# A change to a kernel

A Trainium2 kernel in raw Bass. Each change is traced through the code before it is run; then its result is given, and at the end why.

## The inputs

The reference program's inputs, by name, type and shape:

~~~text
L0_attn_x: float32 [2, 2048, 128]
L0_attn_Wq: float32 [8, 128, 128]
L0_attn_bq: float32 [8, 128]
L0_attn_Wk: float32 [8, 128, 128]
L0_attn_bk: float32 [8, 128]
L0_attn_Wv: float32 [8, 128, 128]
L0_attn_bv: float32 [8, 128]
L0_attn_Wo: float32 [8, 128, 128]
L0_attn_bo: float32 [8, 128]
L0_attn_ln1_s: float32 [8, 128]
L0_attn_ln1_b: float32 [8, 128]
L0_attn_Wf1: float32 [8, 128, 512]
L0_attn_bf1: float32 [8, 512]
L0_attn_Wf2: float32 [8, 512, 128]
L0_attn_bf2: float32 [8, 128]
L0_attn_ln2_s: float32 [8, 128]
L0_attn_ln2_b: float32 [8, 128]
L0_ffn_Wr: float32 [128, 8]
L0_ffn_W1: float32 [8, 128, 512]
L0_ffn_b1: float32 [8, 512]
L0_ffn_W2: float32 [8, 512, 128]
L0_ffn_b2: float32 [8, 128]
~~~

## The kernel

This version passes the check below. Parts that the changes do not touch are left out, as marked.

~~~python
import concourse.bass as bass
from concourse import mybir
from contextlib import ExitStack
L, D, F, E = 8, 128, 512, 8
T, P = 4096, 128
SEQ_TILES = 4
TS = 512
TILES = T // TS
STEPS = L * TILES
TT = T // P
MT = TT + E - 1
MTP = MT + 1
FC = F // P
EPS_LN, EPS_IN, EPS_Z = 1e-6, 1e-5, 1e-6
CQ, CK, CV, CF1 = 0, D, 2 * D, 3 * D
SCOLS = 3 * D + F
CO, CF2, CP = 0, D, D + F
BQ, BK, BV, BO, S1C, B1C, BF2, S2C, B2C, BF1 = range(10)
WCOLS = CP + 9 + FC
PAIRS = MTP // 2
MCOLS = 2 * F + FC
def build(nc, x, spack, wpack, wr, mpack, b2, out):
    f32, f32r, bf16, i32, u32 = mybir.dt.float32, mybir.dt.float32r, mybir.dt.bfloat16, mybir.dt.int32, mybir.dt.uint32
    ALU, ACT, AX = mybir.AluOpType, mybir.ActivationFunctionType, mybir.AxisListType
    ctx = ExitStack()
    with ctx:
        def sb(name, shape, dt=f32):
            return ctx.enter_context(nc.sbuf_tensor(name, shape, dt))
        def sem(name):
            return ctx.enter_context(nc.semaphore(name))
        xs = nc.dram_tensor("moe_in", (MTP * P, D), f32, kind="Internal").ap()
        ys = nc.dram_tensor("moe_out", (MTP * P, D), f32, kind="Internal").ap()
        x0 = sb("x0", [P, TT, D])
        xT = sb("xT", [P, T])
        w = sb("w", [P, 2, WCOLS])
        wst = sb("wst", [P, SCOLS])
        wh = sb("wh", [P, 2, SCOLS], f32r)
        wl = sb("wl", [P, 2, SCOLS], f32r)
        xh = sb("xh", [P, TS], f32r)
        xl = sb("xl", [P, TS], f32r)
        x1h = sb("x1h", [P, TS], f32r)
        x1l = sb("x1l", [P, TS], f32r)
        ident = sb("ident", [P, P])
        qz = sb("qz", [P, TILES, TS])
        mq = sb("mq", [P, 4, TS])
        kvz = sb("kvz", [P, 8, TS])
        kz, vz = kvz[:, 0:4, :], kvz[:, 4:8, :]
        xg = kvz[:, :, :].rearrange("p (t a) (b d) -> p (t a b) d", a=1, d=D)
        mk = sb("mk", [P, 4, TS])
# ... lines 50 to 53 left out
        ybuf = sb("ybuf", [P, 2, TS])
        nbuf = sb("nbuf", [P, 2, TS])
        x1 = sb("x1", [P, 2, TS])
        st = sb("st", [P, 2, 4, 6])
        ag = sb("ag", [P, 2, 4, 2])
# ... lines 59 to 62 left out
        kvp = sb("kvp", [P, TILES])
        ks = sb("ks", [P, 2, 6])
        nwo = sb("nwo", [P, 2, D])
        bo2 = sb("bo2", [P, 2])
# ... lines 67 to 94 left out
        ones_r = sb("ones_r", [1, P])
        wm = sb("wm", [P, 2, MCOLS])
        b2r = sb("b2r", [1, 2, D])
        mx = sb("mx", [P, 2, D])
        mxT = sb("mxT", [P, 2, D])
        mh = sb("mh", [P, 2, FC, P])
        my = sb("my", [P, 2, D])
        res = qz[:, 0:4, :].rearrange("p g (a d) -> p g a d", d=D)
        zero = nbuf[:, 0, :]
        B = [ctx.enter_context(nc.psum_tensor(f"bank{i}", [P, TS], f32)) for i in range(8)]
        QKV, OB, O2, TOK, FEAT, HB = B[0:2], B[2], B[3], B[4], B[5], B[6:8]
        in_x, in_w, in_r = [sem(f"in_x{i}") for i in range(4)], [sem(f"in_w{i}") for i in range(2)], sem("in_r")
        in_s, wh_d, wl_d, xh_d, xl_d, x1h_d, x1l_d = (sem(n) for n in ("in_s", "wh_d", "wl_d", "xh_d", "xl_d", "x1h_d", "x1l_d"))
        consts = sem("consts")
        st0_d, ag0_d, ve0_d, rs0_d, xn_d = sem("st0_d"), sem("ag0_d"), sem("ve0_d"), sem("rs0_d"), sem("xn_d")
        xn_T, xT_d, logits_d, rchain, rexp = sem("xn_T"), sem("xT_d"), sem("logits_d"), sem("rchain"), sem("rexp")
        rdiff, onehot_d, counts_d, slots_d, expid_d = sem("rdiff"), sem("onehot_d"), sem("counts_d"), sem("slots_d"), sem("expid_d")
        zeroed, scattered, gathered = sem("zeroed"), sem("scattered"), sem("gathered")
        m_w = [sem(f"m_w{i}") for i in range(2)]
        m_T, m_xT, m_f1, m_h, m_f2, m_y, m_st = sem("m_T"), sem("m_xT"), sem("m_f1"), sem("m_h"), sem("m_f2"), sem("m_y"), sem("m_st")
        qkv_mm, qkv_ev, min_d, exp_d = sem("qkv_mm"), sem("qkv_ev"), sem("min_d"), sem("exp_d")
        K_d, KV_d, Q_d, cchain, coef_d, nwo_d, bo_mm, bo_d = (sem(n) for n in
            ("K_d", "KV_d", "Q_d", "cchain", "coef_d", "nwo_d", "bo_mm", "bo_d"))
        ln_d, s_d, eq_d = sem("ln_d"), sem("s_d"), sem("eq_d")
        o_mm, o_gelu, h_mm, h_gelu, f2_mm, f2_gelu = (sem(n) for n in ("o_mm", "o_gelu", "h_mm", "h_gelu", "f2_mm", "f2_gelu"))
        y_d, tok_d, bn_d, ag_d, ve_d, rs_d, nrm_d, feat_d, xo_d = ([sem(f"{n}{i}") for i in (1, 2)] for n in
            ("y_d", "tok_d", "bn_d", "ag_d", "ve_d", "rs_d", "nrm_d", "feat_d", "xo_d"))
        fin_T, fin_r1, fin_r2, fin_st = sem("fin_T"), sem("fin_r1"), sem("fin_r2"), [sem(f"fin_st{i}") for i in range(4)]
        block = ctx.enter_context(nc.Block())
        LOOP = range(2, 50)
        def steps(eng, step, first=-6):
            for j in range(first, LOOP.start):
                step(j, lambda k: 0)
            with eng.Fori(0, len(LOOP) // 16, 1) as turn:
                scaled = {k: eng.snap(turn * int(16 * k)) for k in (0.125, 0.25, 5 / 16, 1, 1.25, 2, 3, 4, 5, 15)}
                n = scaled.get
                for j in range(LOOP.start, LOOP.start + 16):
                    step(j, n)
            for j in range(LOOP.stop, STEPS + 2):
                step(j, lambda k: 0)
        def ok(i):
            return 0 <= i < STEPS
        def pair(j):
            if j == 0:
                return 0
            if j < LOOP.stop:
                k = (j - LOOP.start) % 16
                return 1 + 5 * ((j - LOOP.start) // 16) + (0, 2, 6, 8, 12).index(k) if j > 0 and k in (0, 2, 6, 8, 12) else None
            p = 1 + 5 * (len(LOOP) // 16) + (j - LOOP.stop) // 2
            return p if j % 2 == 0 and p < PAIRS else None
        def tile_of(i):
            return slice(i % TILES * TS, (i % TILES + 1) * TS)
        def lay(i):
            return i // TILES % 2
        def vec(i, c):
            return w[:, lay(i), CP + c:CP + c + 1]
        def seq(i):
            return i // SEQ_TILES % 2
        def nseq(i, n):
            return n(0.25) + i // SEQ_TILES + 1
        @block.sync
        def _(eng):
            for c in range(4):
                eng.dma_start(x0[:, 8 * c:8 * c + 8, :],
                              x[c * 1024:(c + 1) * 1024, :].rearrange("(a p) d -> p a d", p=P)).then_inc(in_x[c], 16)
            eng.dma_start(wrs[:, :], wr).then_inc(in_r, 16)
            eng.dma_start(wst[:, :], spack[0, :, :]).then_inc(in_s, 16)
            for m in range(2):
                eng.dma_start(w[:, m, :], wpack[m, :, :]).then_inc(in_w[m], 16)
            eng.wait_ge(consts, 1)
            xz = xs.rearrange("(p a) d -> p (a d)", p=P)
            for c in range(MTP * D // TS):
                eng.dma_start(xz[:, c * TS:(c + 1) * TS], zero).then_inc(zeroed, 16)
            def split_weights(m):
                eng.wait_ge(wl_d, m)
                eng.dma_start(wst[:, :], spack[bass.ds(m, 1), :, :].rearrange("l p c -> p (l c)")).then_inc(in_s, 16)
            def load_experts(row):
                for i in range(2):
                    ex = eng.value_load(exi[0:1, bass.ds(row + i, 1)], min_val=0, max_val=E - 1)
                    eng.dma_start(wm[:, i, :], mpack[bass.ds(ex, 1), :, :].rearrange("e p c -> p (e c)")).then_inc(m_w[i], 16)
                    eng.dma_start(b2r[0:1, i, :], b2[bass.ds(ex, 1), :]).then_inc(m_w[i], 16)
                    eng.dma_start(mx[:, i, :], xs[bass.ds((row + i) * P, P), :]).then_inc(m_w[i], 16)
            def step(j, n):
                if j == -1:
                    eng.wait_ge(expid_d, 1)
                    eng.wait_ge(scattered, 16 * TT)
                    load_experts(0)
                if j % TILES == TILES - 1 and 0 < (j + 9) // TILES < L:
                    split_weights(n(0.125) + (j + 9) // TILES)
                if (j + 7) % TILES == 0 and (j + 7) // TILES < L:
                    m = (j + 7) // TILES
                    if m >= 2:
                        eng.wait_ge(xo_d[1], n(1) + j - 1)
                        eng.dma_start(w[:, m % 2, :], wpack[bass.ds(n(0.125) + m, 1), :, :].rearrange("l p c -> p (l c)")).then_inc(in_w[m % 2], 16)
                p = pair(j)
                if p is not None:
                    eng.wait_ge(m_f2, n(5 / 16) + p + 1)
                    if p + 1 < PAIRS:
                        load_experts(n(5 / 16) * 2 + 2 * (p + 1))
                    eng.wait_ge(m_y, n(5 / 16) + p + 1)
                    eng.dma_start(ys[bass.ds((n(5 / 16) + p) * (2 * P), 2 * P), :].rearrange("(i p) d -> p i d", i=2), my[:, :, :]).then_inc(m_st, 16)
            steps(eng, step, first=-7)
            ov = out.rearrange("(g a p) d -> g p a d", p=P, a=4)
            for g in range(TILES):
                eng.wait_ge(fin_r2, 4 * (g + 1))
                eng.dma_start(ov[g], res[:, g % 4, :, :]).then_inc(fin_st[g % 4], 16)
            for g in range(4):
                eng.wait_ge(fin_st[g], 16 * TILES // 4)
        @block.gpsimd
        def _(eng):
            eng.memset(zero, 0.0).then_inc(consts, 1)
            eng.memset(ident[:, :], 0.0).then_inc(consts, 1)
            eng.memset(mhalf[:, :], -0.5).then_inc(consts, 1)
            eng.memset(epst[:, :], EPS_LN).then_inc(consts, 1)
            eng.memset(one[:, :], 1.0).then_inc(consts, 1)
            eng.memset(onesb[:, :], 1.0).then_inc(consts, 1)
            eng.memset(onest[:, :], 1.0).then_inc(consts, 1)
            eng.memset(ones_r[:, :], 1.0).then_inc(consts, 1)
            eng.iota(w8[:, :], [[-1, E]], base=E, channel_multiplier=0, allow_small_or_imprecise_dtypes=True).then_inc(consts, 1)
            eng.iota(tix[:, :], [[1, MTP]], base=0, channel_multiplier=0, allow_small_or_imprecise_dtypes=True).then_inc(consts, 1)
            eng.wait_ge(consts, 10)
            eng.affine_select(out=ident[:, :], in_=ident[:, :], compare_op=ALU.not_equal, fill=1.0,
                              base=0, pattern=[[-1, P]], channel_multiplier=1).then_inc(consts, 1)
            eng.affine_select(out=tri[:, :], in_=onesb[:, :], compare_op=ALU.is_gt, fill=0.0,
                              base=0, pattern=[[1, P]], channel_multiplier=-1).then_inc(consts, 1)
            eng.wait_ge(ag0_d, 1)
            eng.tensor_scalar(rs0[:, 0, :], ag0[:, :, 1], EPS_IN, 1.0, ALU.add, ALU.mult).then_inc(ve0_d, 1)
            eng.wait_ge(ve0_d, 1)
            eng.tensor_tensor(out=rs0[:, 1, :], in0=rs0[:, 0, :], in1=mhalf[:, :], op=ALU.pow).then_inc(rs0_d, 1)
            eng.wait_ge(slots_d, 1)
            eng.wait_ge(zeroed, 16 * (MTP * D // TS))
            for t in range(TT):
                eng.indirect_dma_start(xs, bass.IndirectOffsetOnAxis(ap=slot[:, t:t + 1], axis=0),
                                       xn[:, t, :], None).then_inc(scattered, 16)
            def norm_root(g, i, n):
                eng.wait_ge(ag_d[i], n(1) + g + 1)
                eng.tensor_tensor(out=ve[:, i, :], in0=ag[:, i, :, 1], in1=epst[:, :], op=ALU.add).then_inc(ve_d[i], 1)
                eng.wait_ge(ve_d[i], n(1) + g + 1)
                eng.tensor_tensor(out=rstd[:, i, :], in0=ve[:, i, :], in1=mhalf[:, 0:4], op=ALU.pow).then_inc(rs_d[i], 1)
            def lower(low, whole, high):
                return eng.tensor_tensor(out=low, in0=whole, in1=high.bitcast(f32), op=ALU.subtract)
            def step(j, n):
                a = j + 6
                if ok(a) and a % TILES == 0:
                    eng.wait_ge(wh_d, n(0.125) + a // TILES + 1)
                    lower(wl[:, lay(a), :], wst[:, :], wh[:, lay(a), :]).then_inc(wl_d, 1)
                if ok(j):
                    norm_root(j, 0, n)
                if ok(a):
                    eng.wait_ge(xh_d, n(1) + a + 1)
                    lower(xl[:, :], xT[:, tile_of(a)], xh[:, :]).then_inc(xl_d, 1)
                if ok(j):
                    eng.wait_ge(x1h_d, n(1) + j + 1)
                    lower(x1l[:, :], x1[:, j % 2, :], x1h[:, :]).then_inc(x1l_d, 1)
                if ok(j - 1):
                    norm_root(j - 1, 1, n)
                if j == 60:
                    eng.wait_ge(m_st, 16 * PAIRS)
                    eng.wait_ge(KV_d, STEPS)
                    for t in range(TT):
                        eng.indirect_dma_start(xg[:, t, :], None, ys,
                                               bass.IndirectOffsetOnAxis(ap=slot[:, t:t + 1], axis=0)).then_inc(gathered, 16)
            steps(eng, step)
        @block.scalar
        def _(eng):
# ... lines 260 to 264 left out
            def expert_gelus(p, n):
                nc.scalar.preload_act_table_set("gelu_and_others")
                for i in range(2):
                    eng.wait_ge(m_f1, n(5 / 16) * 2 + 2 * p + i + 1)
                    for f in range(FC):
                        last = eng.activation(mh[:, i, f, :], HB[i][:, f * P:(f + 1) * P], ACT.Gelu,
                                              bias=wm[:, i, 2 * F + f:2 * F + f + 1])
                    last.then_inc(m_h, 1)
                nc.scalar.preload_act_table_set("gelu_apprx_tanh_and_others")
            def step(j, n):
                if ok(j):
                    eng.wait_ge(o_mm, n(1) + j + 1)
                    eng.activation(OB[:, :], OB[:, :], ACT.Gelu_apprx_tanh, bias=bo2[:, seq(j):seq(j) + 1]).then_inc(o_gelu, 1)
                if ok(j - 1):
                    for f in range(FC):
                        eng.wait_ge(h_mm, n(4) + 4 * (j - 1) + f + 1)
                        eng.activation(hb[:, f, :], HB[f % 2][:, :], ACT.Gelu_apprx_tanh, bias=vec(j - 1, BF1 + f)).then_inc(h_gelu, 1)
                if ok(j - 2):
                    eng.wait_ge(feat_d[1], n(1) + j - 1)
                    eng.activation(xT[:, tile_of(j - 2)], FEAT[:, :], ACT.Identity, scale=vec(j - 2, S2C), bias=vec(j - 2, B2C)).then_inc(xo_d[1], 1)
                if j % 2:
                    window(j, n)
                if pair(j) is not None:
                    expert_gelus(pair(j), n)
                if ok(j - 1):
                    eng.wait_ge(f2_mm, n(1) + j)
                    eng.activation(O2[:, :], O2[:, :], ACT.Gelu_apprx_tanh, bias=vec(j - 1, BF2)).then_inc(f2_gelu, 1)
                if ok(j):
                    eng.wait_ge(feat_d[0], n(1) + j + 1)
                    eng.activation(x1[:, j % 2, :], FEAT[:, :], ACT.Identity, scale=vec(j, S1C), bias=vec(j, B1C)).then_inc(xo_d[0], 1)
                a = j + 6
                if ok(a):
                    if a >= 4:
                        eng.wait_ge(KV_d, n(1) + a - 3)
                        eng.wait_ge(Q_d, n(1) + a - 3)
                    for c, (dst, b) in enumerate(((kz[:, a % 4, :], BK), (qz[:, a % TILES, :], BQ), (vz[:, a % 4, :], BV))):
                        if j % 2 == 0 or c == 2:
                            eng.wait_ge(qkv_mm, n(3) + 3 * a + c + 1)
                            if c == 2:
                                eng.wait_ge(qkv_ev, n(3) + 3 * a + 2)
                            eng.activation(dst, QKV[(3 * a + c) % 2][:, :], ACT.Identity, bias=vec(a, b)).then_inc(qkv_ev, 1)
            def window(j, n):
                ap = [a for a in (j + 4, j + 5) if ok(a)]
                sp = [g for g in (j + 1, j + 2) if ok(g)]
                if ap or sp:
                    nc.scalar.preload_act_table_set("natural_log_exp_and_others")
                for a in ap:
                    eng.wait_ge(min_d, n(2) + 2 * a + 2)
                    eng.activation(mk[:, a % 4, :], mk[:, a % 4, :], ACT.Exp).then_inc(exp_d, 1)
                    eng.activation(mq[:, a % 4, :], mq[:, a % 4, :], ACT.Exp).then_inc(exp_d, 1)
                for g in sp:
                    eng.wait_ge(Q_d, n(1) + g + 1)
                    if j == -1 and g == 0:
                        eng.wait_ge(scattered, 16 * TT)
                    if g % SEQ_TILES == 0:
                        eng.wait_ge(coef_d, nseq(g, n))
                    eng.activation(sz[:, g % 4, :], qz[:, g % TILES, :], ACT.Ln, scale=ks[:, seq(g), 2:3], bias=one[:, 0:1]).then_inc(ln_d, 1)
                for g in sp:
                    eng.wait_ge(ln_d, n(1) + g + 1)
                    eng.activation(sz[:, g % 4, :], sz[:, g % 4, :], ACT.Exp, scale=-1.0).then_inc(s_d, 1)
                if ap or sp:
                    nc.scalar.preload_act_table_set("gelu_apprx_tanh_and_others")
            steps(eng, step)
        @block.vector
        def _(eng):
# ... lines 330 to 341 left out
            def link(ins):
                chain[0] += 1
                ins.then_inc(rchain, 1)
                eng.wait_ge(rchain, chain[0])
# ... lines 346 to 379 left out
                link(eng.scalar_tensor_tensor(out=exf[:, :], in0=tix[:, :], scalar=ntf[0:1, 3, e:e + 1],
                                              in1=exf[:, :], op0=ALU.is_ge, op1=ALU.add))
            eng.tensor_copy(exi[:, :], exf[:, :]).then_inc(expid_d, 1)
            def upper(high, whole):
                return eng.tensor_copy(high, whole)
            def add(g, i, n):
                if i == 0:
                    eng.wait_ge(o_gelu, n(1) + g + 1)
                    eng.tensor_tensor(out=ybuf[:, 0, :], in0=OB[:, :], in1=xT[:, tile_of(g)], op=ALU.add).then_inc(y_d[0], 1)
                else:
                    eng.wait_ge(f2_gelu, n(1) + g + 1)
                    eng.tensor_tensor(out=ybuf[:, 1, :], in0=O2[:, :], in1=x1[:, g % 2, :], op=ALU.add).then_inc(y_d[1], 1)
            def moments(g, i, n):
                eng.wait_ge(tok_d[i], n(1) + g + 1)
                for c in range(4):
                    last = eng.bn_stats(st[:, i, c, :], TOK[:, c * P:(c + 1) * P])
                last.then_inc(bn_d[i], 1)
                eng.wait_ge(in_x[0], 16)
                eng.wait_ge(bn_d[i], n(1) + g + 1)
                for c in range(4):
                    last = eng.bn_aggr(ag[:, i, c, :], st[:, i, c, :])
                last.then_inc(ag_d[i], 1)
            def scale(g, i, n):
                eng.wait_ge(rs_d[i], n(1) + g + 1)
                for c in range(4):
                    last = eng.tensor_scalar(nbuf[:, i, c * P:(c + 1) * P], TOK[:, c * P:(c + 1) * P], ag[:, i, c, 0:1],
                                             rstd[:, i, c:c + 1], ALU.subtract, ALU.mult)
                last.then_inc(nrm_d[i], 1)
            def sums(a, n):
                eng.wait_ge(exp_d, n(2) + 2 * a + 2)
                eng.scalar_tensor_tensor(out=mk[:, a % 4, :], in0=kz[:, a % 4, :], scalar=1.0, in1=mk[:, a % 4, :],
                                         op0=ALU.add, op1=ALU.max, accum_out=kp[:, a % TILES:a % TILES + 1]).then_inc(K_d, 1)
                eng.tensor_scalar(mq[:, a % 4, :], mq[:, a % 4, :], -1.0, 1.0, ALU.add, ALU.add).then_inc(eq_d, 1)
                eng.wait_ge(eq_d, n(1) + a + 1)
                eng.scalar_tensor_tensor(out=qz[:, a % TILES, :], in0=qz[:, a % TILES, :], scalar=1.0, in1=mq[:, a % 4, :],
                                         op0=ALU.add, op1=ALU.max).then_inc(Q_d, 1)
                eng.wait_ge(K_d, n(1) + a + 1)
                eng.wait_ge(qkv_ev, n(3) + 3 * a + 3)
                eng.scalar_tensor_tensor(out=vz[:, a % 4, :], in0=vz[:, a % 4, :], scalar=1.0, in1=mk[:, a % 4, :],
                                         op0=ALU.mult, op1=ALU.mult, accum_out=kvp[:, a % TILES:a % TILES + 1]).then_inc(KV_d, 1)
            def coefficients(a, n):
                s = seq(a)
                first = a % TILES - 3
                def nth(k):
                    return n(1.25) + 5 * (a // SEQ_TILES) + k
                eng.wait_ge(KV_d, n(1) + a + 1)
                eng.tensor_reduce(ks[:, s, 0:1], kp[:, first:first + 4], AX.X, ALU.add).then_inc(cchain, 1)
                eng.tensor_reduce(ks[:, s, 1:2], kvp[:, first:first + 4], AX.X, ALU.add).then_inc(cchain, 1)
                eng.wait_ge(cchain, nth(2))
                eng.tensor_scalar(ks[:, s, 2:3], ks[:, s, 0:1], 1.0 / EPS_Z, None, ALU.mult).then_inc(coef_d, 1)
                eng.tensor_scalar(ks[:, s, 3:4], ks[:, s, 0:1], 1e-30, None, ALU.max).then_inc(cchain, 1)
                eng.wait_ge(cchain, nth(3))
                eng.reciprocal(ks[:, s, 4:5], ks[:, s, 3:4]).then_inc(cchain, 1)
                eng.wait_ge(cchain, nth(4))
                eng.tensor_tensor(out=ks[:, s, 5:6], in0=ks[:, s, 1:2], in1=ks[:, s, 4:5], op=ALU.mult).then_inc(cchain, 1)
                eng.wait_ge(cchain, nth(5))
                eng.tensor_scalar(nwo[:, s, :], w[:, lay(a), CO:CO + D], ks[:, s, 5:6], -1.0, ALU.mult, ALU.mult).then_inc(nwo_d, 1)
            def step(j, n):
                a, p, g = j + 6, pair(j), j + 1
                if ok(a) and a % TILES == 0:
                    eng.wait_ge(in_s, n(2) + 2 * a + 16)
                    upper(wh[:, lay(a), :], wst[:, :]).then_inc(wh_d, 1)
                if ok(j):
                    add(j, 0, n)
                    moments(j, 0, n)
                if p is not None:
                    eng.wait_ge(m_T, n(5 / 16) + p + 1)
                    eng.tensor_copy(mxT[:, :, :], OB[:, 0:2 * P].rearrange("p (i t) -> p i t", i=2)).then_inc(m_xT, 1)
                if ok(a):
                    if a >= TILES:
                        eng.wait_ge(xo_d[1], n(1) + a - TILES + 1)
                    else:
                        eng.wait_ge(xT_d, a + 1)
                    if a >= 1:
                        eng.wait_ge(qkv_mm, n(3) + 3 * a)
                    upper(xh[:, :], xT[:, tile_of(a)]).then_inc(xh_d, 1)
                if ok(j):
                    if j == 0:
                        eng.wait_ge(zeroed, 16 * (MTP * D // TS))
                    scale(j, 0, n)
                if j % 2:
                    for b in (j + 4, j + 5):
                        if ok(b):
                            sums(b, n)
                            if b % SEQ_TILES == 3:
                                coefficients(b, n)
                if ok(a) and j % 2:
                    for c, (dst, b) in enumerate(((kz[:, a % 4, :], BK), (qz[:, a % TILES, :], BQ))):
                        eng.wait_ge(qkv_mm, n(3) + 3 * a + c + 1)
                        eng.tensor_scalar(dst, QKV[(3 * a + c) % 2][:, :], vec(a, b), None, ALU.add).then_inc(qkv_ev, 1)
                if ok(j - 1):
                    add(j - 1, 1, n)
                if ok(j):
                    eng.wait_ge(xo_d[0], n(1) + j + 1)
                    upper(x1h[:, :], x1[:, j % 2, :]).then_inc(x1h_d, 1)
                if p is not None:
                    eng.wait_ge(m_f2, n(5 / 16) + p + 1)
                    if p >= 1:
                        eng.wait_ge(m_st, n(5) + 16 * p)
                    eng.tensor_copy(my[:, :, :], OB[:, 0:2 * D].rearrange("p (i d) -> p i d", i=2)).then_inc(m_y, 1)
                if ok(g) and g % SEQ_TILES == 0:
                    eng.wait_ge(bo_mm, nseq(g, n))
                    eng.tensor_scalar(bo2[:, seq(g):seq(g) + 1], OB[:, 0:1], vec(g, BO), None, ALU.add).then_inc(bo_d, 1)
                if ok(a):
                    eng.wait_ge(qkv_ev, n(3) + 3 * a + 1)
                    eng.tensor_scalar(mk[:, a % 4, :], kz[:, a % 4, :], 0.0, None, ALU.min).then_inc(min_d, 1)
                    eng.wait_ge(qkv_ev, n(3) + 3 * a + 2)
                    eng.tensor_scalar(mq[:, a % 4, :], qz[:, a % TILES, :], 0.0, None, ALU.min).then_inc(min_d, 1)
                if ok(j - 1):
                    moments(j - 1, 1, n)
                    scale(j - 1, 1, n)
            steps(eng, step)
            for g in range(TILES):
                eng.wait_ge(fin_T, 4 * (g + 1))
# ... lines 494 to 505 left out
        def _(eng):
# ... lines 507 to 522 left out
            def W(i, c, width=D):
                return w[:, lay(i), c:c + width]
            def to_tokens(g, i, n):
                eng.wait_ge(y_d[i], n(1) + g + 1)
                if i == 0 and g >= 2:
                    eng.wait_ge(nrm_d[1], n(1) + g - 1)
                if i == 1 and g + 1 < STEPS:
                    eng.wait_ge(nrm_d[0], n(1) + g + 2)
                for c in range(4):
                    last = eng.transpose(TOK[:, c * P:(c + 1) * P], ybuf[:, i, c * P:(c + 1) * P], ident[:, :])
                last.then_inc(tok_d[i], 1)
            def to_features(g, i, n):
                eng.wait_ge(nrm_d[i], n(1) + g + 1)
                if i == 0 and g >= 2:
                    eng.wait_ge(xo_d[1], n(1) + g - 1)
                if i == 1:
                    eng.wait_ge(xo_d[0], n(1) + (g + 2 if g + 1 < STEPS else g + 1))
                for c in range(4):
                    last = eng.transpose(FEAT[:, c * P:(c + 1) * P], nbuf[:, i, c * P:(c + 1) * P], ident[:, :])
                last.then_inc(feat_d[i], 1)
            def split_product(out, i, c, high, low):
                eng.matmul(out, wh[:, lay(i), c:c + P], high, start=True, stop=False)
                eng.matmul(out, wh[:, lay(i), c:c + P], low, start=False, stop=False)
                return eng.matmul(out, wl[:, lay(i), c:c + P], high, start=False, stop=True)
            def expert_rows(p, n):
                for i in range(2):
                    eng.wait_ge(m_w[i], n(15) + 48 * p + 48)
                if p >= 1:
                    eng.wait_ge(m_y, n(5 / 16) + p)
                for i in range(2):
                    last = eng.transpose(OB[:, i * P:(i + 1) * P], mx[:, i, :], ident[:, :])
                last.then_inc(m_T, 1)
            def expert_up(p, n):
                eng.wait_ge(m_xT, n(5 / 16) + p + 1)
                for i in range(2):
                    for f in range(FC):
                        last = eng.matmul(HB[i][:, f * P:(f + 1) * P], wm[:, i, f * P:(f + 1) * P], mxT[:, i, :],
                                          start=True, stop=True)
                    last.then_inc(m_f1, 1)
            def expert_down(p, n):
                for i in range(2):
                    eng.wait_ge(m_h, n(5 / 16) * 2 + 2 * p + i + 1)
                    for f in range(FC):
                        eng.matmul(OB[:, i * D:(i + 1) * D], mh[:, i, f, :], wm[:, i, F + f * D:F + (f + 1) * D],
                                   start=(f == 0), stop=False)
                    last = eng.matmul(OB[:, i * D:(i + 1) * D], ones_r[:, :], b2r[:, i, :], start=False, stop=True)
                last.then_inc(m_f2, 1)
            def project(a, c, n):
                if a % TILES == 0 and c == 0:
                    eng.wait_ge(in_w[lay(a)], n(1) + a // (2 * TILES) * 16 + 16)
                    eng.wait_ge(wl_d, n(0.125) + a // TILES + 1)
                if c == 0:
                    eng.wait_ge(xl_d, n(1) + a + 1)
                if 3 * a + c >= 2:
                    eng.wait_ge(qkv_ev, n(3) + 3 * a + c - 1)
                split_product(QKV[(3 * a + c) % 2][:, :], a, (CK, CQ, CV)[c], xh[:, :], xl[:, :]).then_inc(qkv_mm, 1)
            def step(j, n):
                if ok(j):
                    eng.wait_ge(s_d, n(1) + j + 1)
                    if j % SEQ_TILES == 0:
                        eng.wait_ge(nwo_d, nseq(j, n))
                        eng.wait_ge(bo_d, nseq(j, n))
                    if j >= 1:
                        eng.wait_ge(y_d[0], n(1) + j)
                    eng.matmul(OB[:, :], nwo[:, seq(j), :], sz[:, j % 4, :], start=True, stop=True).then_inc(o_mm, 1)
                if ok(j - 1):
                    g = j - 1
                    eng.wait_ge(x1l_d, n(1) + g + 1)
                    for f in range(FC):
                        if 4 * g + f >= 2:
                            eng.wait_ge(h_gelu, n(4) + 4 * g + f - 1)
                        split_product(HB[f % 2][:, :], g, CF1 + f * P, x1h[:, :], x1l[:, :]).then_inc(h_mm, 1)
                if ok(j):
                    to_tokens(j, 0, n)
                if ok(j - 2):
                    to_features(j - 2, 1, n)
                p = pair(j)
                if p is not None:
                    expert_rows(p, n)
                if ok(j - 1):
                    if g >= 1:
                        eng.wait_ge(y_d[1], n(1) + g)
                    for f in range(FC):
                        if f == 2 and p is not None:
                            eng.wait_ge(h_gelu, n(4) + 4 * g + FC)
                            expert_up(p, n)
                        eng.wait_ge(h_gelu, n(4) + 4 * g + f + 1)
                        last = eng.matmul(O2[:, :], W(g, CF2 + f * D), hb[:, f, :], start=(f == 0), stop=(f == FC - 1))
                    last.then_inc(f2_mm, 1)
                elif p is not None:
                    expert_up(p, n)
                if ok(j):
                    to_features(j, 0, n)
                a = j + 6
                if ok(a):
                    project(a, 0, n)
                    project(a, 1, n)
                if p is not None:
                    expert_down(p, n)
                g = j + 1
                if p is not None:
                    eng.wait_ge(m_y, n(5 / 16) + p + 1)
                if ok(g) and g % SEQ_TILES == 0:
                    eng.wait_ge(nwo_d, nseq(g, n))
                    if j >= 0:
                        eng.wait_ge(y_d[0], n(1) + j + 1)
                    eng.matmul(OB[:, 0:1], W(g, CO), ks[:, seq(g), 5:6], start=True, stop=True).then_inc(bo_mm, 1)
                if ok(j - 1):
                    to_tokens(j - 1, 1, n)
                if ok(a):
                    project(a, 2, n)
            steps(eng, step)
            for g in range(TILES):
                eng.wait_ge(xo_d[1], STEPS - TILES + g + 1)
# ... lines 637 to 640 left out
def kernel(**inputs):
# ... lines 642 to 658 left out
    args = [nc.dram_tensor(n, v.shape, mb.dt.from_np(v.dtype), kind="ExternalInput").ap() for n, v in arrays.items()]
    o = nc.dram_tensor("out", (T, D), mb.dt.float32, kind="ExternalOutput").ap()
# ... lines 661 to 664 left out
~~~

## The check

Each version is built for the chip and then run in the instruction-level simulator with its race detector on. The run must end, and the outputs must be finite and agree with the reference within bounds. A version can fail by a data race, a semaphore race, a deadlock, NaN or inf, wrong values, a read of memory that it has not written, or a refusal by the build. The simulator fills memory that was never written with NaN and refuses most reads of bytes that still belong to an earlier tile.

## Change 1, to the kernel above

~~~diff
--- before.py
+++ after.py
@@ -41,6 +41,7 @@
         x1h = sb("x1h", [P, TS], f32r)
         x1l = sb("x1l", [P, TS], f32r)
         ident = sb("ident", [P, P])
+        nil = sb("nil", [P, SCOLS])
         qz = sb("qz", [P, TILES, TS])
         mq = sb("mq", [P, 4, TS])
         kvz = sb("kvz", [P, 8, TS])
@@ -100,9 +101,9 @@
         mh = sb("mh", [P, 2, FC, P])
         my = sb("my", [P, 2, D])
         res = qz[:, 0:4, :].rearrange("p g (a d) -> p g a d", d=D)
-        zero = nbuf[:, 0, :]
+        zero = nil[:, 0:TS]
         B = [ctx.enter_context(nc.psum_tensor(f"bank{i}", [P, TS], f32)) for i in range(8)]
-        QKV, OB, O2, TOK, FEAT, HB = B[0:2], B[2], B[3], B[4], B[5], B[6:8]
+        QKV, OB, O2, TOK, HB = B[0:2], B[2], B[3], B[4:6], B[6:8]
         in_x, in_w, in_r = [sem(f"in_x{i}") for i in range(4)], [sem(f"in_w{i}") for i in range(2)], sem("in_r")
         in_s, wh_d, wl_d, xh_d, xl_d, x1h_d, x1l_d = (sem(n) for n in ("in_s", "wh_d", "wl_d", "xh_d", "xl_d", "x1h_d", "x1l_d"))
         consts = sem("consts")
@@ -202,7 +203,7 @@
                 eng.wait_ge(fin_st[g], 16 * TILES // 4)
         @block.gpsimd
         def _(eng):
-            eng.memset(zero, 0.0).then_inc(consts, 1)
+            eng.memset(nil[:, :], 0.0).then_inc(consts, 1)
             eng.memset(ident[:, :], 0.0).then_inc(consts, 1)
             eng.memset(mhalf[:, :], -0.5).then_inc(consts, 1)
             eng.memset(epst[:, :], EPS_LN).then_inc(consts, 1)
@@ -231,23 +232,30 @@
                 eng.tensor_tensor(out=ve[:, i, :], in0=ag[:, i, :, 1], in1=epst[:, :], op=ALU.add).then_inc(ve_d[i], 1)
                 eng.wait_ge(ve_d[i], n(1) + g + 1)
                 eng.tensor_tensor(out=rstd[:, i, :], in0=ve[:, i, :], in1=mhalf[:, 0:4], op=ALU.pow).then_inc(rs_d[i], 1)
-            def lower(low, whole, high):
-                return eng.tensor_tensor(out=low, in0=whole, in1=high.bitcast(f32), op=ALU.subtract)
+            def split(high, low, whole, count, high_sem, low_sem):
+                eng.tensor_tensor(out=high, in0=whole, in1=nil[:, 0:whole.shape[1]], op=ALU.add).then_inc(high_sem, 1)
+                eng.wait_ge(high_sem, count)
+                eng.tensor_tensor(out=low, in0=whole, in1=high.bitcast(f32), op=ALU.subtract).then_inc(low_sem, 1)
             def step(j, n):
                 a = j + 6
                 if ok(a) and a % TILES == 0:
-                    eng.wait_ge(wh_d, n(0.125) + a // TILES + 1)
-                    lower(wl[:, lay(a), :], wst[:, :], wh[:, lay(a), :]).then_inc(wl_d, 1)
+                    eng.wait_ge(in_s, n(2) + 2 * a + 16)
+                    split(wh[:, lay(a), :], wl[:, lay(a), :], wst[:, :], n(0.125) + a // TILES + 1, wh_d, wl_d)
+                if ok(j - 2):
+                    norm_root(j - 2, 1, n)
                 if ok(j):
                     norm_root(j, 0, n)
                 if ok(a):
-                    eng.wait_ge(xh_d, n(1) + a + 1)
-                    lower(xl[:, :], xT[:, tile_of(a)], xh[:, :]).then_inc(xl_d, 1)
-                if ok(j):
-                    eng.wait_ge(x1h_d, n(1) + j + 1)
-                    lower(x1l[:, :], x1[:, j % 2, :], x1h[:, :]).then_inc(x1l_d, 1)
-                if ok(j - 1):
-                    norm_root(j - 1, 1, n)
+                    if a >= TILES:
+                        eng.wait_ge(xo_d[1], n(1) + a - TILES + 1)
+                    else:
+                        eng.wait_ge(xT_d, a + 1)
+                    if a >= 1:
+                        eng.wait_ge(qkv_mm, n(3) + 3 * a)
+                    split(xh[:, :], xl[:, :], xT[:, tile_of(a)], n(1) + a + 1, xh_d, xl_d)
+                if ok(j):
+                    eng.wait_ge(xo_d[0], n(1) + j + 1)
+                    split(x1h[:, :], x1l[:, :], x1[:, j % 2, :], n(1) + j + 1, x1h_d, x1l_d)
                 if j == 60:
                     eng.wait_ge(m_st, 16 * PAIRS)
                     eng.wait_ge(KV_d, STEPS)
@@ -279,9 +287,9 @@
                     for f in range(FC):
                         eng.wait_ge(h_mm, n(4) + 4 * (j - 1) + f + 1)
                         eng.activation(hb[:, f, :], HB[f % 2][:, :], ACT.Gelu_apprx_tanh, bias=vec(j - 1, BF1 + f)).then_inc(h_gelu, 1)
-                if ok(j - 2):
+                if ok(j - 2) and j % 2 == 0:
                     eng.wait_ge(feat_d[1], n(1) + j - 1)
-                    eng.activation(xT[:, tile_of(j - 2)], FEAT[:, :], ACT.Identity, scale=vec(j - 2, S2C), bias=vec(j - 2, B2C)).then_inc(xo_d[1], 1)
+                    eng.activation(xT[:, tile_of(j - 2)], OB[:, :], ACT.Identity, scale=vec(j - 2, S2C), bias=vec(j - 2, B2C)).then_inc(xo_d[1], 1)
                 if j % 2:
                     window(j, n)
                 if pair(j) is not None:
@@ -289,9 +297,9 @@
                 if ok(j - 1):
                     eng.wait_ge(f2_mm, n(1) + j)
                     eng.activation(O2[:, :], O2[:, :], ACT.Gelu_apprx_tanh, bias=vec(j - 1, BF2)).then_inc(f2_gelu, 1)
-                if ok(j):
+                if ok(j) and j % 2 == 0:
                     eng.wait_ge(feat_d[0], n(1) + j + 1)
-                    eng.activation(x1[:, j % 2, :], FEAT[:, :], ACT.Identity, scale=vec(j, S1C), bias=vec(j, B1C)).then_inc(xo_d[0], 1)
+                    eng.activation(x1[:, j % 2, :], OB[:, :], ACT.Identity, scale=vec(j, S1C), bias=vec(j, B1C)).then_inc(xo_d[0], 1)
                 a = j + 6
                 if ok(a):
                     if a >= 4:
@@ -380,8 +388,6 @@
                 link(eng.scalar_tensor_tensor(out=exf[:, :], in0=tix[:, :], scalar=ntf[0:1, 3, e:e + 1],
                                               in1=exf[:, :], op0=ALU.is_ge, op1=ALU.add))
             eng.tensor_copy(exi[:, :], exf[:, :]).then_inc(expid_d, 1)
-            def upper(high, whole):
-                return eng.tensor_copy(high, whole)
             def add(g, i, n):
                 if i == 0:
                     eng.wait_ge(o_gelu, n(1) + g + 1)
@@ -392,7 +398,7 @@
             def moments(g, i, n):
                 eng.wait_ge(tok_d[i], n(1) + g + 1)
                 for c in range(4):
-                    last = eng.bn_stats(st[:, i, c, :], TOK[:, c * P:(c + 1) * P])
+                    last = eng.bn_stats(st[:, i, c, :], TOK[i][:, c * P:(c + 1) * P])
                 last.then_inc(bn_d[i], 1)
                 eng.wait_ge(in_x[0], 16)
                 eng.wait_ge(bn_d[i], n(1) + g + 1)
@@ -402,21 +408,23 @@
             def scale(g, i, n):
                 eng.wait_ge(rs_d[i], n(1) + g + 1)
                 for c in range(4):
-                    last = eng.tensor_scalar(nbuf[:, i, c * P:(c + 1) * P], TOK[:, c * P:(c + 1) * P], ag[:, i, c, 0:1],
+                    last = eng.tensor_scalar(nbuf[:, i, c * P:(c + 1) * P], TOK[i][:, c * P:(c + 1) * P], ag[:, i, c, 0:1],
                                              rstd[:, i, c:c + 1], ALU.subtract, ALU.mult)
                 last.then_inc(nrm_d[i], 1)
             def sums(a, n):
-                eng.wait_ge(exp_d, n(2) + 2 * a + 2)
+                eng.wait_ge(exp_d, n(2) + 2 * a + 1)
                 eng.scalar_tensor_tensor(out=mk[:, a % 4, :], in0=kz[:, a % 4, :], scalar=1.0, in1=mk[:, a % 4, :],
                                          op0=ALU.add, op1=ALU.max, accum_out=kp[:, a % TILES:a % TILES + 1]).then_inc(K_d, 1)
+                eng.wait_ge(K_d, n(1) + a + 1)
+                eng.wait_ge(qkv_ev, n(3) + 3 * a + 3)
+                eng.scalar_tensor_tensor(out=vz[:, a % 4, :], in0=vz[:, a % 4, :], scalar=1.0, in1=mk[:, a % 4, :],
+                                         op0=ALU.mult, op1=ALU.mult, accum_out=kvp[:, a % TILES:a % TILES + 1]).then_inc(KV_d, 1)
+            def queries(a, n):
+                eng.wait_ge(exp_d, n(2) + 2 * a + 2)
                 eng.tensor_scalar(mq[:, a % 4, :], mq[:, a % 4, :], -1.0, 1.0, ALU.add, ALU.add).then_inc(eq_d, 1)
                 eng.wait_ge(eq_d, n(1) + a + 1)
                 eng.scalar_tensor_tensor(out=qz[:, a % TILES, :], in0=qz[:, a % TILES, :], scalar=1.0, in1=mq[:, a % 4, :],
                                          op0=ALU.add, op1=ALU.max).then_inc(Q_d, 1)
-                eng.wait_ge(K_d, n(1) + a + 1)
-                eng.wait_ge(qkv_ev, n(3) + 3 * a + 3)
-                eng.scalar_tensor_tensor(out=vz[:, a % 4, :], in0=vz[:, a % 4, :], scalar=1.0, in1=mk[:, a % 4, :],
-                                         op0=ALU.mult, op1=ALU.mult, accum_out=kvp[:, a % TILES:a % TILES + 1]).then_inc(KV_d, 1)
             def coefficients(a, n):
                 s = seq(a)
                 first = a % TILES - 3
@@ -435,59 +443,53 @@
                 eng.wait_ge(cchain, nth(5))
                 eng.tensor_scalar(nwo[:, s, :], w[:, lay(a), CO:CO + D], ks[:, s, 5:6], -1.0, ALU.mult, ALU.mult).then_inc(nwo_d, 1)
             def step(j, n):
-                a, p, g = j + 6, pair(j), j + 1
-                if ok(a) and a % TILES == 0:
-                    eng.wait_ge(in_s, n(2) + 2 * a + 16)
-                    upper(wh[:, lay(a), :], wst[:, :]).then_inc(wh_d, 1)
+                a, p, g, b = j + 6, pair(j), j + 1, j + 4
                 if ok(j):
                     add(j, 0, n)
+                if ok(j - 2):
+                    moments(j - 2, 1, n)
+                if ok(j):
                     moments(j, 0, n)
+                if ok(j - 2):
+                    scale(j - 2, 1, n)
                 if p is not None:
                     eng.wait_ge(m_T, n(5 / 16) + p + 1)
-                    eng.tensor_copy(mxT[:, :, :], OB[:, 0:2 * P].rearrange("p (i t) -> p i t", i=2)).then_inc(m_xT, 1)
-                if ok(a):
-                    if a >= TILES:
-                        eng.wait_ge(xo_d[1], n(1) + a - TILES + 1)
-                    else:
-                        eng.wait_ge(xT_d, a + 1)
-                    if a >= 1:
-                        eng.wait_ge(qkv_mm, n(3) + 3 * a)
-                    upper(xh[:, :], xT[:, tile_of(a)]).then_inc(xh_d, 1)
-                if ok(j):
-                    if j == 0:
-                        eng.wait_ge(zeroed, 16 * (MTP * D // TS))
+                    eng.tensor_copy(mxT[:, :, :], QKV[a % 2][:, 0:2 * P].rearrange("p (i t) -> p i t", i=2)).then_inc(m_xT, 1)
+                if ok(j - 2) and j % 2:
+                    eng.wait_ge(feat_d[1], n(1) + j - 1)
+                    eng.tensor_scalar(xT[:, tile_of(j - 2)], OB[:, :], vec(j - 2, S2C), vec(j - 2, B2C), ALU.mult, ALU.add).then_inc(xo_d[1], 1)
+                if ok(j):
                     scale(j, 0, n)
-                if j % 2:
-                    for b in (j + 4, j + 5):
-                        if ok(b):
-                            sums(b, n)
-                            if b % SEQ_TILES == 3:
-                                coefficients(b, n)
+                if ok(b):
+                    sums(b, n)
+                    if b % SEQ_TILES == 3:
+                        coefficients(b, n)
+                    queries(b, n)
+                if ok(j) and j % 2:
+                    eng.wait_ge(feat_d[0], n(1) + j + 1)
+                    eng.tensor_scalar(x1[:, j % 2, :], OB[:, :], vec(j, S1C), vec(j, B1C), ALU.mult, ALU.add).then_inc(xo_d[0], 1)
                 if ok(a) and j % 2:
-                    for c, (dst, b) in enumerate(((kz[:, a % 4, :], BK), (qz[:, a % TILES, :], BQ))):
+                    if a >= 4:
+                        eng.wait_ge(KV_d, n(1) + a - 3)
+                    eng.wait_ge(qkv_ev, n(3) + 3 * a)
+                    for c, (dst, v) in enumerate(((kz[:, a % 4, :], BK), (qz[:, a % TILES, :], BQ))):
                         eng.wait_ge(qkv_mm, n(3) + 3 * a + c + 1)
-                        eng.tensor_scalar(dst, QKV[(3 * a + c) % 2][:, :], vec(a, b), None, ALU.add).then_inc(qkv_ev, 1)
-                if ok(j - 1):
-                    add(j - 1, 1, n)
-                if ok(j):
-                    eng.wait_ge(xo_d[0], n(1) + j + 1)
-                    upper(x1h[:, :], x1[:, j % 2, :]).then_inc(x1h_d, 1)
-                if p is not None:
-                    eng.wait_ge(m_f2, n(5 / 16) + p + 1)
-                    if p >= 1:
-                        eng.wait_ge(m_st, n(5) + 16 * p)
-                    eng.tensor_copy(my[:, :, :], OB[:, 0:2 * D].rearrange("p (i d) -> p i d", i=2)).then_inc(m_y, 1)
-                if ok(g) and g % SEQ_TILES == 0:
-                    eng.wait_ge(bo_mm, nseq(g, n))
-                    eng.tensor_scalar(bo2[:, seq(g):seq(g) + 1], OB[:, 0:1], vec(g, BO), None, ALU.add).then_inc(bo_d, 1)
+                        eng.tensor_scalar(dst, QKV[(3 * a + c) % 2][:, :], vec(a, v), None, ALU.add).then_inc(qkv_ev, 1)
                 if ok(a):
                     eng.wait_ge(qkv_ev, n(3) + 3 * a + 1)
                     eng.tensor_scalar(mk[:, a % 4, :], kz[:, a % 4, :], 0.0, None, ALU.min).then_inc(min_d, 1)
                     eng.wait_ge(qkv_ev, n(3) + 3 * a + 2)
                     eng.tensor_scalar(mq[:, a % 4, :], qz[:, a % TILES, :], 0.0, None, ALU.min).then_inc(min_d, 1)
+                if p is not None:
+                    eng.wait_ge(m_f2, n(5 / 16) + p + 1)
+                    if p >= 1:
+                        eng.wait_ge(m_st, n(5) + 16 * p)
+                    eng.tensor_copy(my[:, :, :], QKV[(a + 1) % 2][:, 0:2 * D].rearrange("p (i d) -> p i d", i=2)).then_inc(m_y, 1)
+                if ok(g) and g % SEQ_TILES == 0:
+                    eng.wait_ge(bo_mm, nseq(g, n))
+                    eng.tensor_scalar(bo2[:, seq(g):seq(g) + 1], QKV[(a + 1) % 2][:, 0:1], vec(g, BO), None, ALU.add).then_inc(bo_d, 1)
                 if ok(j - 1):
-                    moments(j - 1, 1, n)
-                    scale(j - 1, 1, n)
+                    add(j - 1, 1, n)
             steps(eng, step)
             for g in range(TILES):
                 eng.wait_ge(fin_T, 4 * (g + 1))
@@ -524,33 +526,31 @@
                 return w[:, lay(i), c:c + width]
             def to_tokens(g, i, n):
                 eng.wait_ge(y_d[i], n(1) + g + 1)
-                if i == 0 and g >= 2:
-                    eng.wait_ge(nrm_d[1], n(1) + g - 1)
-                if i == 1 and g + 1 < STEPS:
-                    eng.wait_ge(nrm_d[0], n(1) + g + 2)
-                for c in range(4):
-                    last = eng.transpose(TOK[:, c * P:(c + 1) * P], ybuf[:, i, c * P:(c + 1) * P], ident[:, :])
+                if g >= 1:
+                    eng.wait_ge(nrm_d[i], n(1) + g)
+                for c in range(4):
+                    last = eng.transpose(TOK[i][:, c * P:(c + 1) * P], ybuf[:, i, c * P:(c + 1) * P], ident[:, :])
                 last.then_inc(tok_d[i], 1)
             def to_features(g, i, n):
                 eng.wait_ge(nrm_d[i], n(1) + g + 1)
                 if i == 0 and g >= 2:
                     eng.wait_ge(xo_d[1], n(1) + g - 1)
-                if i == 1:
-                    eng.wait_ge(xo_d[0], n(1) + (g + 2 if g + 1 < STEPS else g + 1))
-                for c in range(4):
-                    last = eng.transpose(FEAT[:, c * P:(c + 1) * P], nbuf[:, i, c * P:(c + 1) * P], ident[:, :])
+                if i == 1 and g + 2 >= STEPS:
+                    eng.wait_ge(xo_d[0], STEPS)
+                    eng.wait_ge(xo_d[1], g)
+                for c in range(4):
+                    last = eng.transpose(OB[:, c * P:(c + 1) * P], nbuf[:, i, c * P:(c + 1) * P], ident[:, :])
                 last.then_inc(feat_d[i], 1)
             def split_product(out, i, c, high, low):
                 eng.matmul(out, wh[:, lay(i), c:c + P], high, start=True, stop=False)
                 eng.matmul(out, wh[:, lay(i), c:c + P], low, start=False, stop=False)
                 return eng.matmul(out, wl[:, lay(i), c:c + P], high, start=False, stop=True)
-            def expert_rows(p, n):
+            def expert_rows(p, a, n):
                 for i in range(2):
                     eng.wait_ge(m_w[i], n(15) + 48 * p + 48)
-                if p >= 1:
-                    eng.wait_ge(m_y, n(5 / 16) + p)
+                eng.wait_ge(qkv_ev, n(3) + 3 * a - 1)
                 for i in range(2):
-                    last = eng.transpose(OB[:, i * P:(i + 1) * P], mx[:, i, :], ident[:, :])
+                    last = eng.transpose(QKV[a % 2][:, i * P:(i + 1) * P], mx[:, i, :], ident[:, :])
                 last.then_inc(m_T, 1)
             def expert_up(p, n):
                 eng.wait_ge(m_xT, n(5 / 16) + p + 1)
@@ -559,13 +559,14 @@
                         last = eng.matmul(HB[i][:, f * P:(f + 1) * P], wm[:, i, f * P:(f + 1) * P], mxT[:, i, :],
                                           start=True, stop=True)
                     last.then_inc(m_f1, 1)
-            def expert_down(p, n):
+            def expert_down(p, a, n):
+                eng.wait_ge(qkv_ev, n(3) + 3 * a + 2)
                 for i in range(2):
                     eng.wait_ge(m_h, n(5 / 16) * 2 + 2 * p + i + 1)
                     for f in range(FC):
-                        eng.matmul(OB[:, i * D:(i + 1) * D], mh[:, i, f, :], wm[:, i, F + f * D:F + (f + 1) * D],
+                        eng.matmul(QKV[(a + 1) % 2][:, i * D:(i + 1) * D], mh[:, i, f, :], wm[:, i, F + f * D:F + (f + 1) * D],
                                    start=(f == 0), stop=False)
-                    last = eng.matmul(OB[:, i * D:(i + 1) * D], ones_r[:, :], b2r[:, i, :], start=False, stop=True)
+                    last = eng.matmul(QKV[(a + 1) % 2][:, i * D:(i + 1) * D], ones_r[:, :], b2r[:, i, :], start=False, stop=True)
                 last.then_inc(m_f2, 1)
             def project(a, c, n):
                 if a % TILES == 0 and c == 0:
@@ -577,60 +578,56 @@
                     eng.wait_ge(qkv_ev, n(3) + 3 * a + c - 1)
                 split_product(QKV[(3 * a + c) % 2][:, :], a, (CK, CQ, CV)[c], xh[:, :], xl[:, :]).then_inc(qkv_mm, 1)
             def step(j, n):
+                a, p, g = j + 6, pair(j), j - 1
                 if ok(j):
                     eng.wait_ge(s_d, n(1) + j + 1)
                     if j % SEQ_TILES == 0:
                         eng.wait_ge(nwo_d, nseq(j, n))
                         eng.wait_ge(bo_d, nseq(j, n))
                     if j >= 1:
-                        eng.wait_ge(y_d[0], n(1) + j)
+                        eng.wait_ge(xo_d[0], n(1) + j)
                     eng.matmul(OB[:, :], nwo[:, seq(j), :], sz[:, j % 4, :], start=True, stop=True).then_inc(o_mm, 1)
-                if ok(j - 1):
-                    g = j - 1
+                if ok(g):
                     eng.wait_ge(x1l_d, n(1) + g + 1)
-                    for f in range(FC):
+                for f in range(FC):
+                    if f == 2 and ok(j - 2):
+                        to_tokens(j - 2, 1, n)
+                    if ok(g):
                         if 4 * g + f >= 2:
                             eng.wait_ge(h_gelu, n(4) + 4 * g + f - 1)
                         split_product(HB[f % 2][:, :], g, CF1 + f * P, x1h[:, :], x1l[:, :]).then_inc(h_mm, 1)
                 if ok(j):
                     to_tokens(j, 0, n)
-                if ok(j - 2):
-                    to_features(j - 2, 1, n)
-                p = pair(j)
                 if p is not None:
-                    expert_rows(p, n)
-                if ok(j - 1):
-                    if g >= 1:
-                        eng.wait_ge(y_d[1], n(1) + g)
-                    for f in range(FC):
-                        if f == 2 and p is not None:
-                            eng.wait_ge(h_gelu, n(4) + 4 * g + FC)
+                    expert_rows(p, a, n)
+                if ok(g) and g >= 1:
+                    eng.wait_ge(y_d[1], n(1) + g)
+                for f in range(FC):
+                    if f == 2:
+                        if ok(j - 2):
+                            to_features(j - 2, 1, n)
+                        if p is not None:
+                            if ok(g):
+                                eng.wait_ge(h_gelu, n(4) + 4 * g + FC)
                             expert_up(p, n)
+                    if ok(g):
                         eng.wait_ge(h_gelu, n(4) + 4 * g + f + 1)
                         last = eng.matmul(O2[:, :], W(g, CF2 + f * D), hb[:, f, :], start=(f == 0), stop=(f == FC - 1))
-                    last.then_inc(f2_mm, 1)
-                elif p is not None:
-                    expert_up(p, n)
+                        if f == FC - 1:
+                            last.then_inc(f2_mm, 1)
                 if ok(j):
                     to_features(j, 0, n)
-                a = j + 6
                 if ok(a):
-                    project(a, 0, n)
-                    project(a, 1, n)
+                    if pair(j - 1) is not None:
+                        eng.wait_ge(m_y, n(5 / 16) + pair(j - 1) + 1)
+                    for c in range(3):
+                        project(a, c, n)
                 if p is not None:
-                    expert_down(p, n)
-                g = j + 1
-                if p is not None:
-                    eng.wait_ge(m_y, n(5 / 16) + p + 1)
-                if ok(g) and g % SEQ_TILES == 0:
-                    eng.wait_ge(nwo_d, nseq(g, n))
-                    if j >= 0:
-                        eng.wait_ge(y_d[0], n(1) + j + 1)
-                    eng.matmul(OB[:, 0:1], W(g, CO), ks[:, seq(g), 5:6], start=True, stop=True).then_inc(bo_mm, 1)
-                if ok(j - 1):
-                    to_tokens(j - 1, 1, n)
-                if ok(a):
-                    project(a, 2, n)
+                    expert_down(p, a, n)
+                if ok(j + 1) and (j + 1) % SEQ_TILES == 0:
+                    eng.wait_ge(nwo_d, nseq(j + 1, n))
+                    eng.wait_ge(qkv_ev, n(3) + min(3 * a + 2, 3 * STEPS))
+                    eng.matmul(QKV[(a + 1) % 2][:, 0:1], W(j + 1, CO), ks[:, seq(j + 1), 5:6], start=True, stop=True).then_inc(bo_mm, 1)
             steps(eng, step)
             for g in range(TILES):
                 eng.wait_ge(xo_d[1], STEPS - TILES + g + 1)
~~~

### Trace

1. Diff in order.
 - New `nil` [P, SCOLS], SCOLS = 896 fp32, 3584 bytes per partition; `zero` becomes `nil[:, 0:TS]` instead of `nbuf[:, 0, :]`.
 - Banks: TOK becomes B[4] and B[5]; FEAT disappears, and features go to OB (B[2]).
 - Pool: memset of `nil`; `split` replaces `upper`/`lower`; `norm_root(j - 2, 1)` moves to the front.
 - Scalar: xT and x1 writes only on even j, from OB.
 - Vector: `sums` is split from `queries`; b = j + 4 each step; odd j writes xT and x1; expert copies and `bo2` read QKV banks; `add(j - 1, 1)` is last.
 - Tensor: waits of `to_tokens`, `to_features`; expert products in QKV[a % 2] and QKV[(a + 1) % 2]; `project` three times together; `bo` product in QKV.

2. Space and operands. Visible large buffers: x0 16384, xT 16384, w 2·(649)·4 = 5192, wst 3584, wh and wl 7168 each, qz 16384, kvz 16384, wm 8224. Some buffers are left out, so the total cannot be formed; growth is 3584 bytes. The Pool `tensor_tensor` reads SBUF only and writes f32r SBUF; the passing kernel had Pool read f32r by bitcast and Vector write f32r. `whole.shape[1]` is 896 or 512, matching `nil`. Adding 0 and rounding to f32r on output gives the high part. No PSUM operand is on Pool.

3. `nil` readiness. Pool waits `consts` >= 10 before `affine_select`, and all ten increments are Pool's own memsets and iotas, so `nil` is complete before any split. Sync's `consts` >= 1 precedes the zero DMAs: which increment meets it? That wait existed before; the first memset is longer now (896 columns against 512) while the next covers 128. The Trainium skill states that the eight Pool cores are not synchronized between consecutive instructions, yet completion of an instruction needs all cores and the Pool queue is strict FIFO; increments therefore come in order in the engine model. The same construct covered 512 columns previously with the same followers. The length does not change the order.

4. Does nbuf still need `zeroed`? `zero` is no longer in nbuf, so Vector's dropped `zeroed` wait at j = 0 is covered by the move. Nothing writes `nil` later.

5. Pool weights split. At a % TILES == 0, `in_s` >= 2a + 16 (16 per layer). wh[lay] was last read by layer m − 2's projections and CF1 products. a = 16 runs at j = 10; last reader of layer 0 is split_product for g = 7, in tensor step 8. Pool at j = 9 waited x1h_d own; at j = 9 `split(x1h)` waits xo_d[0] >= 10, from features j = 9, which Tensor issues after step 9's h products; step 8's are earlier. Ordered. wst reload waits wl_d. Semaphore wh_d is waited on by Pool itself; fine.

6. xh, xl. Pool waits qkv_mm >= 3a, all products of a − 1, before overwriting, and xo_d[1] >= a − 7. x1h/x1l: overwritten for j while products h of j − 1 read them? Pool waits xo_d[0] >= j + 1, after feat_d[0] j + 1, after Tensor's step j h products for g = j − 1; matmuls complete in order. Closed. x1[:, j % 2] written at j: readers are the split j − 2 and `add(j − 2, 1)`. Split of j − 2 reads x1: x1l_d >= j − 1 was waited by Tensor in step j − 1. `add(j − 2, 1)` is done by Vector in step j − 1 end; for scalar's x1 write at even j, feat_d[0] needs nrm_d[0] of j, Vector's, later than that add. Closed.

7. xo_d increments now come from two engines. xo_d[1] for even j by Scalar, odd j by Vector. Is the order between them forced? Value g + 1 for g = j − 2: Vector at odd j waits feat_d[1] >= j − 1, which Tensor gives after `to_features(j − 2, 1)`. Must xo_d[1] of j − 3 be before? In step j − 1, `to_features(j − 1, 0)` waits xo_d[1] >= j − 2, before step j. So increments are ordered. xo_d[0]: step j's o matmul waits xo_d[0] >= j. Ordered. At the end: j = 65, g = 63: i == 1, g + 2 >= 64 so waits xo_d[0] >= 64 and xo_d[1] >= 63. For g = 62 (j = 64) waits xo_d[0] 64, xo_d[1] 62. j = 64 is even (Scalar), 65 odd (Vector). Closed. Detector with qkv_ev: Scalar writes three on even j, Vector two plus Scalar one on odd; Vector waits qkv_ev >= 3a before its first, Scalar c == 2 waits 3a + 2; on even j, Scalar's first waits qkv_mm 3a + 1, and the previous qkv_ev was its own c == 2. Ordered.

8. OB life in step j: o matmul (waits xo_d[0] >= j), gelu by Scalar, `add(j, 0)` read by Vector, y_d[0]; `to_features(j − 2, 1)` after `to_tokens(j, 0)`, which waits y_d[0] >= j + 1; xo_d[1] read; `to_features(j, 0)` waits xo_d[1] >= j − 1; xo_d[0] read; next o waits. At j = 0 and 1, no xo_d[1] wait is needed because no i = 1 features exist. Is OB used earlier by left-out preamble? The left-out setup may use FEAT or TOK names; lines 330–341, 346–379 and 507–522 are unseen, and tail lines 494–505, 637–640 are unchanged by the diff.

9. Tail hunk: the lines 494–505 and 637–640 use unseen banks. With FEAT removed, a reference would be a NameError, and indexing TOK as an array would fail; they cannot be seen.

10. TOK life. `to_tokens(g, i)` waits nrm_d[i] >= g, so `scale` has finished reading TOK[i]. nbuf[i] overwritten by scale(g, i) while features of g − 1 read? For i = 0: Vector at j waits rs_d; chain tok_d[0] j + 1 follows Tensor's step j − 1 features. For i = 1: scale(j − 2, 1) follows tok_d[1] >= j − 1, issued in step j, after step j − 1 features. ybuf[1]: `add(j − 1, 1)` writes; reader to_tokens(j − 2, 1) finished as tok_d[1] was waited by moments in step j. ybuf[0] likewise.

11. Pool order deadlock: Pool step j does norm_root(j − 2, 1) then norm_root(j, 0). Vector does moments(j − 2, 1), moments(j, 0), scale(j − 2, 1), which matches. st/ag/rstd overwrite: moments(j, 0) rewrites ag[0] after scale(j − 1, 0), since it waits tok_d[0] >= j + 1 and to_tokens(j, 0) waited nrm_d[0] >= j; Pool's read of ag is before rs_d. rstd written by Pool at g after scale(g − 1) by ag_d chain. Closed.

12. QKV with experts. Step j, bank indices: K in a % 2, Q in (a + 1) % 2, V in a % 2 (3a ≡ a). Previous step a − 1: K in (a − 1) % 2, Q in a % 2, V in (a + 1) % 2. expert_rows writes QKV[a % 2], after Q of a − 1 is evacuated: event number 3(a − 1) + 2 = 3a − 1. Wait matches. mxT read by Vector; then K of a writes QKV[a % 2]: project waits qkv_ev 3a − 1 only; is m_xT waited? expert_up waits m_xT at f == 2 before project. Closed. expert_down writes (a + 1) % 2 after Q's event 3a + 2: matches. Then `my` read; bo product on the same bank.

13. Does bo wait for m_y? Bo follows expert_down on Tensor without m_y when p is not None: its `start=True` write to QKV[(a + 1) % 2][:, 0:1] may land while Vector still reads columns 0:256. Do p and bo coincide? Bo needs (j + 1) % 4 == 0, so j = −1, 3, 7, 11, 15. pair(j): 0, or k = (j − 2) % 16 in {0, 2, 6, 8, 12}, all even, so even j; the tail has even j. No coincidence. Experts at j even and bo at j odd. The following step: K of a + 1 writes (a + 1) % 2; it waits m_y of pair(j − 1). But before this, in step j + 1, expert_rows writes QKV[(a + 1) % 2]; p would need consecutive steps, impossible. Bo read: after j odd, next step even may have p: expert_rows writes QKV[(a + 1) % 2] where bo2 is read; Tensor's step j + 1 waits bo_d at (j + 1) % 4 == 0. Closed.

14. Out-of-range a. pair(j) at tail: j = 50..., PAIRS = 20, p = 16 + (j − 50)/2, j = 50, 52, 54, 56, a up to 62. The final bo at j = 59: a = 65, bound 192; fine. At j = −1: a = 5, 17. At j = 59, Q bank last events complete.

15. Vector/Scalar order. Vector step: sums(b = j + 4) needs exp_d from window at odd j (a = j + 4, j + 5). For even j, b = j + 4 was j' + 5 in window of j − 1. Both available. V event of b, step j − 2. For odd j, window waits min_d 2(j + 5) + 2, given by Vector in step j − 1. The window's sp g = j + 1, j + 2 wait Q_d >= g + 1 ≤ j + 3, from queries in step j − 2 or j − 1. At j = 3, g = 4 waits coef_d 2, i.e. b = 7 at j = 3! nseq(4) = 2; coefficients(7) run in Vector step 3 after sums(7), which waits exp_d 15, emitted in the same window before sp. Vector before that in step 3: scale(3, 0), needing features only of earlier items; xT for odd j is Vector's own and waits feat_d[1] from Tensor, which needs f == 2 O2 with h_gelu from Scalar before window. No cycle: expert parts absent at odd j.

16. mk slot: min writes mk[a % 4] with a = j + 6, while KV of a − 4 = j + 2 was done earlier on Vector in step j − 2. kz[a % 4] write by Scalar waits KV_d and Q_d a − 3. qz[a % 8] written by Vector: old item a − 8 = j − 2, read by Ln in Scalar; s_d j − 1 is waited by Tensor long before. mq[a % 4]: queries(a − 4) on Vector earlier. Closed.

17. HB banks. Step j: h products f = 0, 1 wait h_gelu; expert_up writes HB at f == 2 after h_gelu 4g + 4; gelu readers m_h are waited by expert_down before next h products. For j = 0, g = −1, no wait and no earlier use. Tensor in step j: at f == 2 to_tokens(j − 2, 1) waits y_d[1] >= j − 1, from add(j − 2, 1) in Vector step j − 1, after bo2 and `my`; Tensor has finished those. Vector step j starts with add(j, 0), then moments(j − 2, 1), both supplied before to_tokens(j, 0). to_features(j − 2, 1) needs scale(j − 2, 1), which follows moments(j, 0), fed by to_tokens(j, 0). Vector then takes m_T: expert_rows is after to_tokens(j, 0). Fine. O2: f = 0 waits y_d[1] >= g.

18. Scalar even step: feat_d[1] before expert_gelus; features precede expert_up at f == 2, matching. Pool: xh split waits xo_d[1] of a − 8 = j − 2; matches. The Vector wait qkv_ev >= 3a is V of a − 1, Scalar's step j − 1 end; no cycle. Scalar's f2_mm at odd j after window needs nothing later. coefficients writes ks[:, s] and nwo[:, s] for b at j + 4; old readers of that s are two sequences back, j − 4 and earlier; bo read long finished.

19. Weight reload w at j: sync waits xo_d[1] >= j − 1 with m = (j + 7) // 8, j = 9: item 7's features complete, xo_d[1] >= 8. Layer 0's other readers, BF2 and O2 products, precede. Slots fit with `in_w` unchanged.

20. Weighing: no fault follows. The riskiest access is expert output in QKV[(a + 1) % 2] against the next step's K product, closed by `eng.wait_ge(m_y, n(5 / 16) + pair(j - 1) + 1)`. In the looped body, pair(j − 1) at j = 18 would use the last k of the Python body only: j = 2 calls pair(1), which has k = (1 − 2) % 16 = 15, None; correct for j = 18 as well, k = 15. At j = 50, pair(49) is None. At j = 1, pair(0) = 0, fine. What remains is unseen preamble and tail use of FEAT or TOK. A pass is expected.

Verdict before the run: it passes the check (chance of passing: 75 in 100).

### Result

The version passed the check.

## Why change 1 passed

A near version failed with a semaphore race:

~~~text
SemaphoreRace: DVE (I-3256) increments semaphore 143:qkv_ev from 3 to 4 and is not ordered after PE (I-5604)'s wait for it >= 3, which can be met by Activation (I-1639) (incremented it to 3) and also by this update: on hardware the wait may pass after either.
~~~

From that version to this one:

~~~diff
--- before.py
+++ after.py
@@ -472,4 +472,5 @@
                     if a >= 4:
                         eng.wait_ge(KV_d, n(1) + a - 3)
+                    eng.wait_ge(qkv_ev, n(3) + 3 * a)
                     for c, (dst, v) in enumerate(((kz[:, a % 4, :], BK), (qz[:, a % TILES, :], BQ))):
                         eng.wait_ge(qkv_mm, n(3) + 3 * a + c + 1)
~~~

The place that could most easily have broken is the hand-over of `qkv_ev` between two incrementing engines. Scalar adds V of every item. On odd j, Vector adds K and Q.

In the kernel before the change, odd steps ran `sums` for j + 4 and j + 5. The second is item a - 1, so its `eng.wait_ge(qkv_ev, n(3) + 3 * a + 3)` already held Vector until V of the previous item was out. The change runs only b = j + 4, which asks for three events fewer. The added `eng.wait_ge(qkv_ev, n(3) + 3 * a)` restores the order.

The near version lacks only that line. Its message fits j = -5, a = 1. The PE wait for >= 3 is likely `project(1, 1)`, since 3·1 + 1 - 1 = 3. Vector needed only `qkv_mm` >= 4, and `project(1, 0)` had asked only for `qkv_ev` >= 2. Vector's K event could therefore be the third, in place of Scalar's V of item 0. The Q product of item 1 would then overwrite `QKV[0]`, where that V lies (bank overwrite: not run).

The rule comes from the message: a wait must not be met by either of two unordered increments. The pass settles nothing about the chip.

The trace in hindsight. Step 7 decided it: "Vector waits qkv_ev >= 3a before its first" is the line the near version lacks. Step 20 instead ranked the `m_y` wait as riskiest; no run shown tests that.

Step 2, "2·(649)·4 = 5192": WCOLS is 640 + 9 + 4 = 653, so 5224 bytes.

Step 15, "from queries in step j − 2 or j − 1": `queries(b)` has b = j + 4, so items j + 1 and j + 2 come from steps j - 3 and j - 2. The conclusion stands.

Steps 8 and 9 left the unseen setup and tail open, and step 2 the space total. The pass settles these for the build and simulator.

To carry over. When a change moves work between steps and two engines increment one semaphore, check which wait in the moved work kept their increments in order, and that the first increment is still ordered after the other engine's last one, or after each wait that it must not meet.
